# A change to a kernel

A Trainium2 kernel in raw Bass. Each change is traced through the code before it is run; then its result is given, and at the end why.

## The inputs

From the reference program:

~~~python
kernel_name = 'mk_flamingo_gated_d4_seqx_r8_9f570c'
~~~

The reference program's inputs, by name, type and shape:

~~~text
x: float32 [4, 512, 128]
ctx_1024: float32 [4, 154, 128]
mask_BxS2_bf1: bool [4, 154]
g_xattn: float32 [4]
g_ffn: float32 [4]
L0_xattn_Wq: float32 [128, 128]
L0_xattn_Wk: float32 [128, 128]
L0_xattn_Wv: float32 [128, 128]
L0_xattn_Wo: float32 [128, 128]
L0_xattn_q_norm_w: float32 [8]
L0_xattn_k_norm_w: float32 [8]
L0_ffn_gate_w: float32 [128, 8]
L0_ffn_gate_b: float32 [8]
L0_ffn_w1: float32 [8, 128, 512]
L0_ffn_b1: float32 [8, 512]
L0_ffn_w2: float32 [8, 512, 128]
L0_ffn_b2: float32 [8, 128]
L1_xattn_Wq: float32 [128, 1024]
L1_xattn_bq: float32 [1024]
L1_xattn_Wk: float32 [128, 1024]
L1_xattn_bk: float32 [1024]
L1_xattn_Wv: float32 [128, 1024]
L1_xattn_bv: float32 [1024]
L1_xattn_Wo: float32 [1024, 128]
L1_xattn_bo: float32 [128]
L1_xattn_ln_gamma: float32 [128]
L1_xattn_ln_beta: float32 [128]
L1_ffn_gate_w: float32 [128, 8]
L1_ffn_gate_up_w: float32 [8, 128, 512]
L1_ffn_down_w: float32 [8, 256, 128]
L2_xattn_Wq: float32 [128, 128]
L2_xattn_bq: float32 [128]
L2_xattn_Wk: float32 [128, 128]
L2_xattn_bk: float32 [128]
L2_xattn_Wv: float32 [128, 128]
L2_xattn_bv: float32 [128]
L2_xattn_Wo: float32 [128, 128]
L2_xattn_bo: float32 [128]
L2_ffn_w_ln1: float32 [128]
L2_ffn_Wq: float32 [128, 1024]
L2_ffn_Wkva: float32 [128, 48]
L2_ffn_Wkvb: float32 [16, 512]
L2_ffn_Wo: float32 [1024, 128]
L2_ffn_w_ln2: float32 [128]
L2_ffn_Wgate: float32 [128, 8]
L2_ffn_expert_bias: float32 [8]
L2_ffn_Wg: float32 [8, 128, 64]
L2_ffn_Wu: float32 [8, 128, 64]
L2_ffn_Wd: float32 [8, 64, 128]
L2_ffn_sWg: float32 [1, 128, 64]
L2_ffn_sWu: float32 [1, 128, 64]
L2_ffn_sWd: float32 [1, 64, 128]
L3_xattn_wq: float32 [8, 8]
L3_xattn_bq: float32 [8]
L3_xattn_wk: float32 [8, 8]
L3_xattn_bk: float32 [8]
L3_xattn_wv: float32 [8, 8]
L3_xattn_bv: float32 [8]
L3_xattn_wo: float32 [128, 128]
L3_xattn_bo: float32 [128]
L3_ffn_gate_w: float32 [16, 128]
L3_ffn_w_gate_up: float32 [16, 128, 128]
L3_ffn_w_down: float32 [16, 64, 128]
L3_ffn_shared_w_gate: float32 [352, 128]
L3_ffn_shared_w_up: float32 [352, 128]
L3_ffn_shared_w_down: float32 [128, 352]
L3_ffn_shared_gate_w: float32 [1, 128]
~~~

## The kernel

This version passes the check below. Parts that the changes do not touch are left out, as marked.

~~~python
from contextlib import ExitStack
import concourse.bass as bass
from concourse import mybir
import numpy as np
F32 = mybir.dt.float32
BF16 = mybir.dt.bfloat16
U8 = mybir.dt.uint8
ALU = mybir.AluOpType
ACT = mybir.ActivationFunctionType
X_AXIS = mybir.AxisListType.X
P = 128
D = 128
B = 4
SEQ = 512
QT = SEQ // P
# ... lines 16 to 30 left out
        self.ident = self.sb("ident", [P, P])
        self.identb = self.sb("identb", [P, P], BF16)
# ... lines 33 to 48 left out
        self.psum = ctx.enter_context(nc.psum_tensor("psum", [P, 8, 512], F32))
    def sb(self, name, shape, dt=F32):
        return self.ctx.enter_context(self.nc.sbuf_tensor(name, shape, dt))
# ... lines 52 to 67 left out
            def _(sp):
                sp.dma_start(ctx_rows[:], io["ctx"].rearrange("b (c p) d -> p (b c) d", p=KC)).then_inc(ctx_in, 16)
                xv = io["x"].rearrange("b (t p) d -> p (b t) d", p=P)
                for b in range(B):
                    sp.dma_start(core.resid[:, 4 * b:4 * b + 4, :], xv[:, 4 * b:4 * b + 4, :]).then_inc(x_in[b], 16)
                sp.dma_start(core.gate[:, 0:4], io["g_xattn"].partition_broadcast(P)).then_inc(gate_in, 16)
                sp.dma_start(core.gate[:, 4:8], io["g_ffn"].partition_broadcast(P)).then_inc(gate_in, 16)
# ... lines 75 to 108 left out
            def _(pe):
                pe.wait_ge(ctx_in, 16)
                pe.wait_ge(ident_made, 1)
                for k in range(2 * B):
                    last = nc.tensor.transpose(core.psum[:, k // 4, (k % 4) * KC:(k % 4 + 1) * KC],
                                               ctx_rows[:, k, :], core.ident[0:KC, 0:KC])
                last.then_inc(ctx_ps, 1)
            @block.scalar
            def _(act):
                for dst, src, sem, _ in loads:
                    act.dma_start(dst, src).then_inc(sem, 16)
                act.wait_ge(zeroed, len(core.padded))
                act.wait_ge(gate_in, 32)
                nc.scalar.activation(core.gate[:], core.gate[:], ACT.Tanh)
                act.wait_ge(ctx_ps, 1)
                for k in range(2):
                    nc.scalar.activation(core.ctxT[:, k * 4 * KC:(k + 1) * 4 * KC],
                                         core.psum[:, k, 0:4 * KC], ACT.Copy).then_inc(ctx_made, 1)
            @block.vector
            def _(dve):
                for n in range(NT):
                    if n % 4 == 0:
                        dve.wait_ge(x_in[n // 4], 16)
                    nc.vector.bn_stats(parts[:, n, :], core.resid[:, n, :]).then_inc(parts_made, 1)
                for n in range(NT):
                    dve.wait_ge(parts_made, n + 1)
                    last = nc.vector.bn_aggr(core.stat[:, n, :], parts[:, n, :])
                last.then_inc(parts_made, 1)
                dve.wait_ge(ctx_made, 2)
                dve.wait_ge(groups, 5)
                by_batch = core.ctxT[:].rearrange("p (b k) -> p b k", b=B)
                nc.vector.tensor_copy(core.ctxt[:, :, :, 0:CTX - P], by_batch[:, :, P:CTX].unsqueeze(2).to_broadcast([P, B, 4, CTX - P]))
                nc.vector.tensor_scalar(core.ctxp[:, :, 0:CTX], by_batch, 1.0, None, ALU.mult)
# ... lines 142 to 149 left out
    def step(self, ins):
        self.n += 1
        ins.then_inc(self.sem, 1)
        return self.n
    def done(self, n=None):
        self.eng.wait_ge(self.sem, at(self.trip, self.per, self.n if n is None else n))
    def close(self):
        assert self.n == self.per, f"{self.n} steps a trip, not {self.per}"
def rows_rstd(core, name, dve_sem, act_sem, rms=False):
# ... lines 159 to 174 left out
def wide_attention(core, L, w, gate, loaded, n_loads, late_loads, slots_out, slots_gate, grouped):
    nc, psum = core.nc, core.psum
# ... lines 177 to 181 left out
    H0, H1, OV, OUT = 4, 5, 6, 7
# ... lines 183 to 187 left out
    with ExitStack() as scope:
        def sb(name, shape, dt=F32):
            return scope.enter_context(nc.sbuf_tensor(f"{L}_{name}", shape, dt))
# ... lines 191 to 212 left out
        rows = got[:].rearrange("p (b t d) -> p b t d", b=2, d=D)
# ... lines 214 to 217 left out
        with nc.Block() as block:
            @block.sync
            def _(sp):
                sp.wait_ge(back[1], 16 * 2 * QT)
                for dst, src, sem, _ in late_loads:
                    sp.dma_start(dst, src).then_inc(sem, 16)
# ... lines 224 to 505 left out
            def _(dve):
                v = Steps(dve, s["vec"], 0, 0)
# ... lines 508 to 529 left out
                def value(b, i, bank):
# ... lines 531 to 533 left out
                    cols = slice((i % 2) * 512, (i % 2 + 1) * 512)
# ... lines 535 to 641 left out
def add_rows(core, v, b, src, gate, new, base=None):
    rb = core.resid[:, bass.ds(b * QT, QT), :].rearrange("p t d -> p (t d)") if base is None else base
    v.step(core.nc.vector.scalar_tensor_tensor(out=new[:].rearrange("p t d -> p (t d)"), in0=src,
                                               scalar=1.0 if gate is None else core.gate[:, gate:gate + 1],
                                               in1=rb, op0=ALU.mult, op1=ALU.add))
    v.done()
def keep_rows(core, v, b, new, parts, mv, dest=None):
# ... lines 649 to 667 left out
def narrow_attention(core, L, w, gate, kind, loaded, n_loads, late_loads=(), router=None, dispatch=None, pending=None):
    nc, psum = core.nc, core.psum
# ... lines 670 to 674 left out
    LANES, OUT, SUMS = 2, 6, 7
# ... lines 676 to 686 left out
    with ExitStack() as scope:
        def sb(name, shape, dt=F32):
            return scope.enter_context(nc.sbuf_tensor(f"{L}_{name}", shape, dt))
# ... lines 690 to 748 left out
        with nc.Block() as block:
# ... lines 750 to 802 left out
            def _(pool):
                pool.wait_ge(loaded, 16 * n_loads)
                if plain:
                    hm = core.hmask[:].rearrange("p (c j) -> p c j", c=NG).unsqueeze(3).to_broadcast([P, NG, NG, DK])
                    for dst, src in ((wkp[:].rearrange("p j d c -> p c j d"), w["wk"]), (wqp[:].rearrange("p j d c -> p c j d"), w["wq"]),
                                     (wvb[:].rearrange("p (c j) d -> p c j d", c=NG), w["wv"])):
                        nc.gpsimd.tensor_tensor(dst, src[:].unsqueeze(1).unsqueeze(1).to_broadcast([P, NG, NG, DK]), hm, ALU.mult).then_inc(s["prep"], 1)
                if masked:
                    nc.gpsimd.tensor_copy(wqp[:], w["wq"][:].rearrange("p (c j d) -> p j d c", c=NG, j=NG)).then_inc(s["prep"], 1)
                nc.gpsimd.memset(kc[:, :, CTX:KP], 0.0).then_inc(s["k_zero"], 1)
                nc.gpsimd.memset(k4[:], 0.0).then_inc(s["k_zero"], 1)
                if pending:
                    for b in (2, 3):
                        for x in range(2 * QT):
                            t, r = x // 2, x % 2
                            n = b * QT + t
                            nc.gpsimd.indirect_dma_start(out=got[:, b - 2, x * D:(x + 1) * D], out_offset=None, in_=pending.source,
                                                         in_offset=bass.IndirectOffsetOnAxis(core.slot_of[:, r, n:n + 1], 0)).then_inc(fetched[b], 16)
                if router:
                    router.constants(nc.gpsimd)
                if dispatch:
                    dispatch.constants(nc.gpsimd)
                    dispatch.scatter(nc.gpsimd, 0, first_rows, 0, dispatch.HOSTED)
                if not rope:
                    pool.wait_ge(s["bias"], 2)
                    for b in range(B):
                        pool.wait_ge(s["xn"], b + 1)
                        rows = core.resid[:, b * QT:(b + 1) * QT, :]
                        nc.gpsimd.tensor_tensor(rows, rows, gbo[:].unsqueeze(1).to_broadcast([P, QT, D]), ALU.add).then_inc(s["biased"], 1)
            @block.tensor
            def _(pe):
# ... lines 834 to 872 left out
                def first_scores(m):
# ... lines 874 to 886 left out
                    _, half, _, off, count, _ = unit(2 * m)
# ... lines 888 to 896 left out
                def scores(f, i0, i1):
                    if f >= B:
                        return
                    for i in range(i0, i1):
                        n = UNITS * f + i
                        _, half, h, off, count, bank = unit(n)
# ... lines 903 to 924 left out
                def max_rows(p):
                    pe.wait_ge(s["mx"], UNITS // 2 * (p + 1))
                    cols = negmax[:, p // 2 % 2, p % 2].rearrange("p j e -> p (j e)").rearrange("p (x t) -> p t x", t=QT)
# ... lines 928 to 1236 left out
            def _(dve):
                v = Steps(dve, s["vec"], 0, 0)
# ... lines 1239 to 1308 left out
                def rotated(x, rows, nt, root, cs, sn, wn, done):
# ... lines 1310 to 1332 left out
                    for t in range(nt):
                        nc.vector.tensor_tensor(xg[:, t, :, :, lo], ag[:, t, :, :, lo], bg[:, t, :, :, lo], ALU.subtract).then_inc(s[done], 1)
# ... lines 1335 to 1348 left out
                def maxima(f, i0, i1):
                    if f >= B:
                        return
                    for i in range(i0, i1):
                        n = UNITS * f + i
                        _, half, h, off, count, bank = unit(n)
                        if f >= 2 and i % 6 == 0:
                            dve.wait_ge(s["mt_ps"], 2 * (f - 2) + half + 1)
# ... lines 1357 to 1360 left out
                def normalised(b):
# ... lines 1362 to 1368 left out
                    for x in range(2):
                        cols = slice(x * 256, (x + 1) * 256)
                        nc.vector.tensor_tensor(oT[:, cols], ov[:, cols], rsum[:, cols], ALU.mult).then_inc(s["on"], 1)
# ... lines 1372 to 1386 left out
                dve.wait_ge(s["sd"], 1)
# ... lines 1388 to 1415 left out
                if not rope:
                    dve.wait_ge(s["bias_ps"], 1)
                    nc.vector.tensor_tensor(gbo[:], psum[:, OUT, 0:D], w["bo"][:], ALU.add).then_inc(s["bias"], 1)
# ... lines 1419 to 1463 left out
class Router:
    def __init__(self, core, scope, L, w, E, loaded, n_loads, extra=None, x1=None):
        self.core, self.nc, self.w, self.E = core, core.nc, w, E
        self.loaded, self.n_loads = loaded, n_loads
        self.extra, self.x1 = extra, x1
        self.NL = E + (extra == "sigmoid")
        self.s = {n: core.nc.alloc_semaphore(f"{L}_{n}") for n in (
            "var0", "sd0", "rconst", "xn", "xt_ps", "xt", "lg_ps", "lg", "gap", "th")}
        def sb(name, shape, dt=F32):
            return scope.enter_context(core.nc.sbuf_tensor(f"{L}_{name}", shape, dt))
# ... lines 1474 to 1478 left out
        self.eq = sb("eq", [P, QT, E])
        self.score = sb("score", [P, QT, E])
# ... lines 1481 to 1489 left out
    def spread(self, dve, v):
        core, s = self.core, self.s
        mean, var = core.stat[:, 0:QT, 0], core.stat[:, 0:QT, 1]
        if self.x1 is None:
            self.nc.vector.tensor_scalar(self.std0[:], var, LN_EPS, None, ALU.add).then_inc(s["var0"], 1)
        else:
            v.step(self.nc.vector.tensor_tensor(self.rstd0[:], mean, mean, ALU.mult))
            v.done()
            self.nc.vector.scalar_tensor_tensor(out=self.std0[:], in0=self.rstd0[:], scalar=LN_EPS, in1=var,
                                                op0=ALU.add, op1=ALU.add).then_inc(s["var0"], 1)
# ... lines 1500 to 1508 left out
    def front(self, dve, f, rows, rstd):
        nc, core, at0 = self.nc, self.core, 0 if rstd is self.rstd0 else f * QT
        for t in range(QT):
            n = f * QT + t
            if self.x1 is None:
                ins = nc.vector.tensor_scalar(rows[:, t, :], core.resid[:, n, :], core.stat[:, n, 0:1], rstd[:, at0 + t:at0 + t + 1],
                                              ALU.subtract, ALU.mult)
# ... lines 1516 to 1519 left out
    def rowsT(self, pe, f, rows, bank):
        pe.wait_ge(self.s["xn"], f + 1)
        for t in range(QT):
            last = self.nc.tensor.transpose(self.core.psum[:, bank, t * P:(t + 1) * P], rows[:, t, :], self.core.ident[:])
        last.then_inc(self.s["xt_ps"], 1)
    def rows_out(self, act, f, to, bank):
        act.wait_ge(self.s["xt_ps"], f + 1)
        self.nc.scalar.activation(to, self.core.psum[:, bank, :], ACT.Copy).then_inc(self.s["xt"], 1)
# ... lines 1528 to 1534 left out
    def best(self, dve, v, f, r, bank):
        nc, s, E, NL = self.nc, self.s, self.E, self.NL
# ... lines 1537 to 1552 left out
        v.step(nc.vector.tensor_tensor(self.eq[:], src, across(self.top[:, r, :]), ALU.is_equal))
        v.done()
        v.step(nc.vector.tensor_tensor(self.score[:], self.eq[:], revb, ALU.mult))
        v.done()
        v.step(nc.vector.tensor_reduce(self.pick[:], self.score[:], X_AXIS, ALU.max))
# ... lines 1558 to 1564 left out
        if self.extra == "sigmoid":
            v.step(nc.vector.tensor_copy(self.gap[:, 1, :], self.lg[:, :, E]))
        nc.vector.tensor_tensor(self.gap[:, 0, :], self.top[:, 0, :], self.top[:, 1, :], ALU.subtract).then_inc(s["gap"], 1)
    def root(self, act, f):
        act.wait_ge(self.s["gap"], f + 1)
        self.nc.scalar.activation(self.gap[:], self.gap[:], ACT.Tanh, scale=0.5).then_inc(self.s["th"], 1)
def experts(router, L, w, gate, units, loaded, n_loads, final=None):
    core, E, extra, x1 = router.core, router.E, router.extra, router.x1
# ... lines 1573 to 1587 stand in the diff
        xn = sb("xn", [P, QT, D])
# ... lines 1589 to 1601 stand in the diff
        parts = sb("parts", [P, QT, 6])
        mv = sb("mv", [P, QT, 2])
        half = sb("half", [P, 2, SEQ])
        hid = sb("hid", [P, 3, SEQ])
# ... lines 1606 to 1641 stand in the diff
                    if n % NU == 0:
                        pe.wait_ge(r["xt"], b + 1)
                    if n >= 2:
# ... lines 1645 to 1659 stand in the diff
                    pe.wait_ge(s["hid"], n + 1)
                    if u == 0 and b:
                        pe.wait_ge(s["outT"], b)
                    nc.tensor.matmul(psum[:, OUT, :], wd, hid[0:rows, n % 3, :], start=(u == 0), stop=(u == NU - 1)).then_inc(s["down"], 1)
                def turned(b):
                    pe.wait_ge(s["outT"], b + 1)
                    if b:
                        pe.wait_ge(s["sum" if final is None else "ready"], b)
                    for t in range(QT):
                        last = nc.tensor.transpose(psum[:, RESULT, t * P:(t + 1) * P], outT[:, t * P:(t + 1) * P], core.ident[:])
# ... lines 1670 to 1683 stand in the diff
                    if b + 1 < B:
                        if u == TURN:
                            rowsT(b + 1)
                        if u == LOGITS:
                            router.logits(pe, b + 1, xnT[(b + 1) % 2], ROUTE)
                        if u == SHARES:
                            sharesT(b + 1)
                turned(B - 1)
            @block.scalar
            def _(act):
                stats_s(act)
                act.wait_ge(loaded, 16 * n_loads)
                def rowsT(f):
                    if f >= 2:
                        act.wait_ge(s["up"], NU * (f - 1))
                    router.rows_out(act, f, xnT[f % 2][:], ROUTE)
                def silu(n):
                    rows = units[n % NU][2]
                    act.wait_ge(s["gate_up"], n + 1)
                    if n >= 2:
                        act.wait_ge(s["hid"], n - 1)
# ... lines 1705 to 1711 stand in the diff
                        act.wait_ge(s["out"], b)
                    nc.scalar.activation(outT[:], psum[:, OUT, :], ACT.Copy).then_inc(s["outT"], 1)
                router.root(act, 0)
                silu(0)
                shared(0)
                for n in range(1, B * NU):
                    b, u = n // NU, n % NU
                    silu(n)
                    if b and u == 0:
                        out(b - 1)
                    if b + 1 < B:
                        if u == TURN + 1:
                            rowsT(b + 1)
                        if u == TOP2 + 1:
                            router.root(act, b + 1)
                        if u == SHARES + 1:
                            shared(b + 1)
                out(B - 1)
            @block.vector
            def _(dve):
                v = Steps(dve, s["vec"], 0, 0)
# ... lines 1733 to 1737 left out
                    dve.wait_ge(r["xt_ps"], f)
                    router.front(dve, f, xn, core.rstd)
                def weights(f):
                    dve.wait_ge(r["th"], f + 1)
                    v.step(nc.vector.tensor_scalar(wt[:, 0, :], gap[:, 0, :], 0.5, 0.5, ALU.mult, ALU.add))
                    v.step(nc.vector.tensor_scalar(wt[:, 1, :], gap[:, 0, :], -0.5, 0.5, ALU.mult, ALU.add))
                    v.done()
# ... lines 1745 to 1765 stand in the diff
                    up = psum[0:rows, 2 * (n % 2) + 1, :]
                    dve.wait_ge(s["silu"], n + 1)
                    dve.wait_ge(s["up"], n + 1)
                    if n >= 3:
                        dve.wait_ge(s["down"], n - 2)
                    if col is None:
                        nc.vector.tensor_tensor(hid[0:rows, n % 3, :], sg[0:rows, n % 2, :], up, ALU.mult).then_inc(s["hid"], 1)
                        return
                    if n >= 2:
# ... lines 1775 to 1782 stand in the diff
                    if final is None:
                        if b:
                            dve.wait_ge(s["sum"], b)
                        nc.vector.tensor_tensor(acc[:].rearrange("p t d -> p (t d)"), rows,
                                                x1[:, b * QT:(b + 1) * QT, :].rearrange("p t d -> p (t d)"), ALU.add).then_inc(s["sum"], 1)
                        dve.wait_ge(s["sum"], b + 1)
                        update_rows(core, v, b, acc[:].rearrange("p t d -> p (t d)"), gate, new, parts, mv)
                    else:
                        if b >= 2:
                            dve.wait_ge(stored[b - 2], 16)
# ... lines 1793 to 1801 stand in the diff
                    product(n)
                    if b and u == 1:
                        finished(b - 1)
                    if b + 1 < B:
                        f = b + 1
                        if u == FRONT:
                            front(f)
                        if u == TOP1:
                            router.best(dve, v, f, 0, ROUTE)
                        if u == TOP2:
                            router.best(dve, v, f, 1, ROUTE)
# ... lines 1813 to 1815 left out
class Dispatch:
    GROUPS = ((0, 8), (8, 12), (12, 16))
    HOSTED = 5
    def __init__(self, core, scope, L, w, loaded, n_loads, capacity, slots_in, zeroed):
        self.core, self.nc, self.w = core, core.nc, w
        self.loaded, self.n_loads = loaded, n_loads
        self.E, self.capacity, self.slots_in, self.zeroed = 8, capacity, slots_in, zeroed
        self.slots = self.E * capacity
        self.s = {n: core.nc.alloc_semaphore(f"{L}_{n}") for n in (
            "const", "var", "sd", "xn", "xt_ps", "xt", "lg_ps", "lg", "cum", "gap", "rank_ps", "slot", "of", "spread")}
        E = self.E
        def sb(name, shape, dt=F32):
            return scope.enter_context(core.nc.sbuf_tensor(f"{L}_{name}", shape, dt))
# ... lines 1829 to 1833 left out
        self.before = sb("before", [P, 3, E], BF16)
# ... lines 1835 to 1840 left out
        self.pair = sb("pair", [P, 2, QT, D])
        self.rows = sb("rows", [P, QT, D])
        self.N_CONST = 2 * E + 3
    def constants(self, pool):
        s, E = self.s, self.E
        for e in range(E):
            pool.memset(self.rev[:, e:e + 1], float(E - e)).then_inc(s["const"], 1)
            pool.memset(self.first[:, e:e + 1], float(e * self.capacity - 1)).then_inc(s["const"], 1)
        pool.memset(self.before[:], 0.0).then_inc(s["const"], 1)
        pool.memset(self.tri[:], 1.0).then_inc(s["const"], 1)
        pool.iota(self.lane[:].rearrange("p r t -> p (r t)"), [[P, 2 * NT]], base=self.slots, channel_multiplier=1).then_inc(s["const"], 1)
        pool.wait_ge(s["const"], self.N_CONST)
        pool.affine_select(out=self.tri[:], in_=self.tri[:], compare_op=ALU.is_ge, fill=0.0, base=0,
                           pattern=[[1, P]], channel_multiplier=-1).then_inc(s["const"], 1)
    def spread(self, k):
        t0, t1 = self.GROUPS[k]
        self.nc.vector.tensor_scalar(self.core.std[:, t0:t1], self.core.stat[:, t0:t1, 1], LN_EPS, None, ALU.add).then_inc(self.s["var"], 1)
    def spread_root(self, act, k):
        t0, t1 = self.GROUPS[k]
        act.wait_ge(self.s["var"], k + 1)
        self.nc.scalar.activation(self.core.std[:, t0:t1], self.core.std[:, t0:t1], ACT.Sqrt).then_inc(self.s["sd"], 1)
    def front(self, dve, v, k, rows):
        t0, t1 = self.GROUPS[k]
        core = self.core
        dve.wait_ge(self.s["sd"], k + 1)
# ... lines 1866 to 1876 left out
    def rows_out(self, act, b, to, bank):
        act.wait_ge(self.s["xt_ps"], b + 1)
        self.nc.scalar.activation(to, self.core.psum[:, bank, :], ACT.Copy).then_inc(self.s["xt"], 1)
# ... lines 1880 to 1889 left out
        n, E = t1 - t0, self.E
# ... lines 1891 to 1893 left out
    def best(self, dve, v, k, lg, tmp):
        nc, s, E = self.nc, self.s, self.E
        t0, t1 = self.GROUPS[k]
        n = t1 - t0
        lg2, eq, score, oh, pick, top = tmp["lg2"], tmp["eq"], tmp["score"], tmp["oh"], tmp["pick"], tmp["top"]
# ... lines 1899 to 1902 left out
        dve.wait_ge(s["const"], self.N_CONST + 1)
# ... lines 1904 to 1930 left out
        nc.vector.tensor_tensor(self.gap[:, t0:t1], top[:, 0, :], top[:, 1, :], ALU.subtract).then_inc(s["gap"], 1)
    def ranks(self, pe, k, bank):
        t0, t1 = self.GROUPS[k]
        nc, E = self.nc, self.E
# ... lines 1935 to 1943 left out
        nc, s, E = self.nc, self.s, self.E
# ... lines 1945 to 1965 left out
    def scatter(self, pool, k, rows, t0, t1):
# ... lines 1967 to 1970 left out
        for n in range(first + t0, first + t1):
            for r in range(2):
                pool.indirect_dma_start(out=self.slots_in, out_offset=bass.IndirectOffsetOnAxis(self.to[:, r, n:n + 1], 0),
                                        in_=rows[:, n - first, :], in_offset=None).then_inc(self.s["spread"], 16)
# ... lines 1975 to 1987 left out
def sparse_experts(dispatch, L, w, loaded, n_loads, b2, slots_out):
    core, capacity, slots_in = dispatch.core, dispatch.capacity, dispatch.slots_in
    nc, psum = core.nc, core.psum
    E, NC = 8, 4
# ... lines 1992 to 1995 left out
    TURN, DOWN, UP = (0, 4), (1, 2), (5, 6, 7, 3)
    s = {n: nc.alloc_semaphore(f"{L}_{n}") for n in (
        "vec", "b2_in", "th", "st_ps", "st", "up", "hid", "down", "y", "stored")}
    rows_in = [nc.alloc_semaphore(f"{L}_rows_in{u}") for u in range(UNITS)]
    def last_unit(e):
        return (capacity * (e + 1) - 1) // SEQ
    with ExitStack() as scope:
        def sb(name, shape, dt=F32):
            return scope.enter_context(nc.sbuf_tensor(f"{L}_{name}", shape, dt))
# ... lines 2005 to 2010 left out
        hid = sb("hid", [P, 2, NC, capacity])
# ... lines 2012 to 2014 left out
        with nc.Block() as block:
            @block.sync
            def _(sp):
                sp.dma_start(b2b[:], b2.partition_broadcast(P)).then_inc(s["b2_in"], 16)
                sp.wait_ge(dispatch.s["spread"], 16 * 2 * NT)
                for u in range(UNITS):
                    sp.dma_start(xs[:, u], slots_in[u * SEQ:(u + 1) * SEQ, :].rearrange("(t p) d -> p t d", p=P)).then_inc(rows_in[u], 16)
                for e in range(E):
                    sp.wait_ge(s["y"], e + 1)
                    for m, n in TILES:
                        r0 = e * capacity + m * P
                        sp.dma_start(slots_out[r0:r0 + n, :], ys[0:n, e, m, :]).then_inc(s["stored"], 16)
                sp.wait_ge(s["stored"], 16 * E * len(TILES))
            @block.gpsimd
            def _(pool):
                dispatch.scatter(nc.gpsimd, 0, dispatch.pair[:].rearrange("p f t d -> p (f t) d"), dispatch.HOSTED, 2 * QT)
                dispatch.scatter(nc.gpsimd, 1, dispatch.rows, 0, QT)
                dispatch.scatter(nc.gpsimd, 2, xn, 0, QT)
            @block.tensor
            def _(pe):
# ... lines 2035 to 2041 left out
                def up(e):
                    pe.wait_ge(s["st"], last_unit(e) + 1)
                    for c in range(NC):
                        n = NC * e + c
                        if n >= len(UP):
                            pe.wait_ge(s["hid"], n - len(UP) + 1)
                        nc.tensor.matmul(psum[:, UP[n % len(UP)], 0:capacity], w["w1"][:, e, c * P:(c + 1) * P],
                                         xsT[:, e * capacity:(e + 1) * capacity], start=True, stop=True).then_inc(s["up"], 1)
                def down(e):
                    pe.wait_ge(s["hid"], NC * (e + 1))
# ... lines 2052 to 2057 left out
                    last.then_inc(s["down"], 1)
# ... lines 2059 to 2075 left out
            def _(act):
                dispatch.spread_root(act, 2)
                dispatch.rows_out(act, 3, xnT[:], 3)
                act.wait_ge(dispatch.s["gap"], 3)
                nc.scalar.activation(dispatch.gap[:], dispatch.gap[:], ACT.Tanh, scale=0.5).then_inc(s["th"], 1)
                for e in range(E):
                    for c in range(NC):
                        n = NC * e + c
                        act.wait_ge(s["up"], n + 1)
                        if c == 0 and e >= 2:
                            act.wait_ge(s["down"], e - 1)
                        nc.scalar.activation(hid[:, e % 2, c, :], psum[:, UP[n % len(UP)], 0:capacity], ACT.Relu,
                                             bias=w["b1"][:, e, c:c + 1]).then_inc(s["hid"], 1)
            @block.vector
            def _(dve):
                v = Steps(dve, s["vec"], 0, 0)
# ... lines 2092 to 2121 left out
class Grouped:
# ... lines 2123 to 2125 left out
        self.core, self.nc, self.w = core, core.nc, w
        self.loaded, self.n_loads = loaded, n_loads
        self.E, self.slots_in, self.zeroed = 8, slots_in, zeroed
        self.s = {n: core.nc.alloc_semaphore(f"{L}_{n}") for n in (
            "const", "var", "sd", "xn", "xt_ps", "xt", "lg_ps", "lg", "cum", "gap", "rank_ps", "rank", "slot", "table", "spread")}
        E, n = self.E, 2 * QT
        def sb(name, shape, dt=F32):
            return scope.enter_context(core.nc.sbuf_tensor(f"{L}_{name}", shape, dt))
        self.rev = sb("rev", [P, E])
        self.step = sb("step", [P, E])
# ... lines 2136 to 2154 left out
        s, E = self.s, self.E
# ... lines 2156 to 2166 left out
    def spread(self, k):
        t0 = 2 * QT * k
        own = slice(t0, t0 + 2 * QT)
        self.nc.vector.tensor_scalar(self.core.std[:, own], self.core.stat[:, own, 1], LN_EPS, None, ALU.add).then_inc(self.s["var"], 1)
# ... lines 2171 to 2175 left out
        core, k = self.core, b // 2
# ... lines 2177 to 2203 left out
    def best(self, dve, v, k, r, bank):
        nc, s, E, n = self.nc, self.s, self.E, 2 * QT
        lg, lg2, eq, score = (self.work[:, x * n * E:(x + 1) * n * E].rearrange("p (t e) -> p t e", e=E) for x in range(4))
# ... lines 2207 to 2234 left out
        nc, E, n = self.nc, self.E, 2 * QT
# ... lines 2236 to 2244 left out
        nc, s, E, n = self.nc, self.s, self.E, 2 * QT
# ... lines 2246 to 2272 left out
        nc, E, R = self.nc, self.E, self.ROOM
# ... lines 2274 to 2305 left out
def grouped_experts(grouped, L, w, gate, loaded, n_loads, slots_out):
    core, nc, slots_in = grouped.core, grouped.core.nc, grouped.slots_in
    psum, g = core.psum, grouped.s
    TILES, F = grouped.TILES, 256
    GROUPS, QUADS = 2, (grouped.TILES + 3) // 4
    STEPS = TILES + 3
    ADD_AT = (11, 12, 13, 19, 20, 21)
    TURN, UP, HT, Y, ROUTE = 0, (1, 2), (3, 4), (5, 6), 7
# ... lines 2314 to 2316 left out
    stored = [nc.alloc_semaphore(f"{L}_stored{q}") for q in range(GROUPS * QUADS)]
# ... lines 2318 to 2322 left out
    with ExitStack() as scope:
        def sb(name, shape, dt=F32):
            return scope.enter_context(nc.sbuf_tensor(f"{L}_{name}", shape, dt))
# ... lines 2326 to 2330 left out
        hid = sb("hid", [P, 3, F])
# ... lines 2332 to 2338 left out
        with nc.Block() as block:
            @block.sync
            def _(sp):
                def loads(k):
                    sp.wait_ge(g["spread"], 16 * 4 * QT * (k + 1))
                    for q in range(k * QUADS, (k + 1) * QUADS):
                        r0 = (q % QUADS) * SEQ
                        m = in_quad(q)
                        sp.dma_start(xs[:, q, 0:m, :], slots_in[k][r0:r0 + m * P, :].rearrange("(t p) d -> p t d", p=P)).then_inc(rows_in[q], 16)
                def stores(k, q0, q1):
                    for q in range(k * QUADS + q0, k * QUADS + q1):
                        r0 = (q % QUADS) * SEQ
                        m = in_quad(q)
                        sp.wait_ge(s["y"], q + 1)
                        sp.dma_start(slots_out[k][r0:r0 + m * P, :].rearrange("(t p) d -> p t d", p=P), ys[:, q % 3, 0:m, :]).then_inc(stored[q], 16)
                loads(0)
                stores(0, 0, QUADS - 2)
                loads(1)
                stores(0, QUADS - 2, QUADS)
                stores(1, 0, QUADS)
                for q in range(QUADS, 2 * QUADS):
                    sp.wait_ge(stored[q], 16)
            @block.gpsimd
            def _(pool):
                grouped.scatter(nc.gpsimd, 1, xn[:].rearrange("p b t d -> p (b t) d"), 0, 2 * QT)
                for q in range(QUADS):
                    pool.wait_ge(stored[q], 16)
                for b in range(2):
                    for x in range(2 * QT):
                        t, r = x // 2, x % 2
                        if x and r == 0:
                            pool.wait_ge(back[b], 16 * x)
                        n = b * QT + t
                        nc.gpsimd.indirect_dma_start(out=got[:, b, x * D:(x + 1) * D], out_offset=None, in_=slots_out[0],
                                                     in_offset=bass.IndirectOffsetOnAxis(grouped.to[:, r, n:n + 1], 0)).then_inc(back[b], 16)
            @block.tensor
            def _(pe):
# ... lines 2376 to 2383 left out
                def up(i):
# ... lines 2385 to 2398 left out
                def down(i):
# ... lines 2400 to 2430 left out
            def _(act):
# ... lines 2432 to 2438 left out
                def silu(i):
# ... lines 2440 to 2469 left out
                v = Steps(dve, s["vec"], 0, 0)
# ... lines 2471 to 2474 left out
                    nc.vector.tensor_tensor(hid[:, i % 3, :], sg[:, i % 2, :], psum[:, UP[i % len(UP)], F:2 * F], ALU.mult).then_inc(s["hid"], 1)
# ... lines 2476 to 2519 left out
def causal_attention(core, L, w, x1, loaded, n_loads, router):
    nc, psum = core.nc, core.psum
# ... lines 2522 to 2529 left out
    TURN, VAL, IN = 4, 6, 7
# ... lines 2531 to 2545 left out
    with ExitStack() as scope:
        def sb(name, shape, dt=F32):
            return scope.enter_context(nc.sbuf_tensor(f"{L}_{name}", shape, dt))
# ... lines 2549 to 2600 left out
        with nc.Block() as block:
# ... lines 2602 to 2793 left out
            def _(act):
# ... lines 2795 to 2800 left out
                nc.scalar.activation(wkT[:, :, 0:R], psum[:, 1, 0:NQUAD * R].rearrange("p (c r) -> p c r", r=R), ACT.Copy).then_inc(s["wt"], 1)
# ... lines 2802 to 2804 left out
                nc.scalar.activation(wqnT[:].rearrange("p c d -> p (c d)"), psum[:, 0, :], ACT.Copy).then_inc(s["wt"], 1)
# ... lines 2806 to 2810 left out
                nc.scalar.activation(wvo[:].rearrange("p c d -> p (c d)"), psum[:, 6, :], ACT.Copy).then_inc(s["wvo"], 1)
# ... lines 2812 to 2853 left out
                def values(q):
# ... lines 2855 to 2857 left out
                    nc.scalar.activation(oT[:, q % NQUAD, :], psum[:, VAL, :], ACT.Copy).then_inc(s["o"], 1)
# ... lines 2859 to 2873 left out
            def _(dve):
                stats_v(dve)
                v = Steps(dve, s["vec"], 0, 0)
# ... lines 2877 to 2941 left out
                dve.wait_ge(s["const"], 5)
# ... lines 2943 to 2976 left out
def build(nc, io):
    with ExitStack() as ctx:
        core = Core(nc, ctx)
        loads, late_loads, layers = [], [], []
        def load(L, w, sem, name, shape, src, dt=F32, dst=None):
# ... lines 2982 to 2992 left out
            (late_loads if late else loads).append((w[name][:] if dst is None else dst(w[name]), src, sem, len(layers)))
# ... lines 2994 to 3001 left out
        L, w, sem = "L0x", {}, core.sem("L0x_loaded")
# ... lines 3003 to 3015 left out
        layers.append(lambda router, a=a: narrow_attention(core, a[0], a[1], 0, "rope", a[2], a[3],
                                                           [x for x in loads if 0 < x[3]], None, router))
        L, w, sem = "L0f", {}, core.sem("L0f_loaded")
# ... lines 3019 to 3022 left out
        core.arena = core.sb("expert_arena", [P, 2 * 8 * 512])
        core.arena_used = 0
# ... lines 3025 to 3035 left out
        layers.append((lambda early, a=a: Dispatch(core, early, a[0], a[1], a[2], a[3], CAPACITY, a[5], a[7]),
                       lambda dispatch, a=a: sparse_experts(dispatch, a[0], a[1], a[2], a[3], a[4], a[6])))
        L, w, sem = "L1x", {}, core.sem("L1x_loaded")
        n0 = len(loads) + len(late_loads)
        core.projections = core.sb("projections", [P, 4, H * 64])
        for k, n in enumerate(("q", "k", "v")):
# ... lines 3042 to 3053 left out
        layers.append(lambda router, a=a: wide_attention(core, a[0], a[1], 1, a[2], a[3], late_loads, slots_out, 4, router))
        L, w, sem = "L1f", {}, core.sem("L1f_loaded")
# ... lines 3056 to 3060 left out
        core.spare = w["gu"], w["dn"]
# ... lines 3062 to 3065 left out
        for x in group_in:
            loads.append((x.rearrange("(t p) d -> p t d", p=P), core.zero[:].unsqueeze(1).to_broadcast([P, Grouped.TILES, D]),
                          group_zeroed, len(layers)))
        layers.append((lambda early, a=a: Grouped(core, early, a[0], a[1], a[2], a[3], a[4], a[6]),
                       lambda grouped, a=a: grouped_experts(grouped, a[0], a[1], 5, a[2], a[3], a[5])))
        L, w, sem = "L2x", {}, core.sem("L2x_loaded")
# ... lines 3072 to 3081 left out
        core.padded.append(w["mask"])
        w["pad"] = pad
        a = (L, w, sem, len(loads) + len(late_loads) - n0)
        layers.append(lambda router, a=a: narrow_attention(core, a[0], a[1], 2, "mask", a[2], a[3], pending=Pending(group_out[1], 5)))
        layers.append(None)
        x1 = core.sb("x1", [P, NT, D])
        L, w, sem = "L2a", {}, core.sem("L2a_loaded")
# ... lines 3089 to 3097 left out
        L, w, sem = "L2f", {}, core.sem("L2f_loaded")
        n0 = len(loads) + len(late_loads)
        load(L, w, sem, "gate", [P, 8], io["L2_ffn_Wgate"])
        load(L, w, sem, "gate_b", [P, 8], io["L2_ffn_expert_bias"].partition_broadcast(P))
        load(L, w, sem, "ln2", [P, D], io["L2_ffn_w_ln2"].partition_broadcast(P))
        load(L, w, sem, "wg", [P, 9, 64], io["L2_ffn_Wg"].rearrange("e c i -> c e i"), dst=lambda x: x[:, 0:8, :])
        load(L, w, sem, "wg", [P, 9, 64], io["L2_ffn_sWg"].rearrange("e c i -> c e i"), dst=lambda x: x[:, 8:9, :])
        load(L, w, sem, "wu", [P, 9, 64], io["L2_ffn_Wu"].rearrange("e c i -> c e i"), dst=lambda x: x[:, 0:8, :])
        load(L, w, sem, "wu", [P, 9, 64], io["L2_ffn_sWu"].rearrange("e c i -> c e i"), dst=lambda x: x[:, 8:9, :])
        load(L, w, sem, "wd", [P, 5, D], io["L2_ffn_Wd"].rearrange("(a e) i d -> (e i) a d", e=2), dst=lambda x: x[:, 0:4, :])
# ... lines 3108 to 3115 stand in the diff
                       lambda router, a=a2: experts(router, a[0], a[1], 6, a[4], a[2], a[3])))
        L, w, sem = "L3x", {}, core.sem("L3x_loaded")
        n0 = len(loads) + len(late_loads)
        for n in ("q", "k", "v"):
            load(L, w, sem, "w" + n, [P, 8], io[f"L3_xattn_w{n}"])
        regrouped(L, w, sem, "wo", D, io["L3_xattn_wo"])
        for n in ("q", "k"):
# ... lines 3123 to 3127 left out
        layers.append(lambda router, a=a: narrow_attention(core, a[0], a[1], 3, "plain", a[2], a[3], (), router))
        L, w, sem = "L3f", {}, core.sem("L3f_loaded")
# ... lines 3130 to 3133 left out
        load(L, w, sem, "wg", [P, 16, 64], gu[:, :, 0:64])
        load(L, w, sem, "wu", [P, 16, 64], gu[:, :, 64:128])
        load(L, w, sem, "wd", [P, 8, D], io["L3_ffn_w_down"].rearrange("(a e) i d -> (e i) a d", e=2))
# ... lines 3137 to 3141 left out
        items = [pair(w["wg"], w["wu"], w["wd"], i) for i in range(8)]
        widths = [P, P, 96]
        items += [(w["swg"][:, k * P:k * P + m], w["swu"][:, k * P:k * P + m], m, 16, w["swd"][0:m, k, :]) for k, m in enumerate(widths)]
        a = (L, w, sem, len(loads) + len(late_loads) - n0, items)
        layers.append((lambda early, a=a: Router(core, early, a[0], a[1], 16, a[2], a[3], extra="sigmoid"),
                       lambda router, a=a: experts(router, a[0], a[1], 7, a[4], a[2], a[3], io["out"])))
        setup(core, io, [x for x in loads if x[3] == 0])
# ... lines 3149 to 3155 left out
def kernel(**inputs):
    import concourse.bacc as _bacc
    from concourse.bass_utils import run_bass_kernel_spmd as _run
    c = {k: np.asarray(v) for k, v in inputs.items()}
# ... lines 3160 to 3216 left out
~~~

## The check

Each version is built for the chip and then run in the instruction-level simulator with its race detector on. The run must end, and the outputs must be finite and agree with the reference within bounds. A version can fail by a data race, a semaphore race, a deadlock, NaN or inf, wrong values, a read of memory that it has not written, or a refusal by the build. The simulator fills memory that was never written with NaN and refuses most reads of bytes that still belong to an earlier tile.

## Change 1, to the kernel above

~~~diff
--- before.py
+++ after.py
@@ -1573,15 +1573,18 @@
     nc, psum = core.nc, core.psum
     NC = E + (extra == "sigmoid")
     NU = len(units)
-    SPREAD, RESULT, OUT, ROUTE = 4, 5, 6, 7
+    RESULT, OUT, ROUTE = 5, 6, 7
     FRONT, TURN, LOGITS, TOP1 = 0, 0, 1, 2
     TOP2, WEIGHTS, SHARES = (3, 5, 6) if NU >= 8 else (2, 3, 3)
     s = {n: nc.alloc_semaphore(f"{L}_{n}") for n in (
-        "var", "sd", "vec", "gate_up", "up", "silu", "spread", "hid", "down", "outT", "out", "const", "sel", "ready",
+        "var", "sd", "vec", "gate_up", "up", "silu", "hid", "down", "outT", "out", "ready",
         "share", "share_ps", "shares", "sum")}
+    cols = sorted({x[3] for x in units if x[3] is not None})
+    spread_in = {c: nc.alloc_semaphore(f"{L}_spread_in{c}") for c in cols}
     stored = [nc.alloc_semaphore(f"{L}_stored{b}") for b in range(B)]
     r, oh, eq, score, gap = router.s, router.oh, router.eq, router.score, router.gap
-    K3 = 3 * NC
+    first_use = {c: [x[3] for x in units].index(c) for c in cols}
+    last_use = {c: max(u for u, x in enumerate(units) if x[3] == c) for c in cols}
     with ExitStack() as scope:
         def sb(name, shape, dt=F32):
             return scope.enter_context(nc.sbuf_tensor(f"{L}_{name}", shape, dt))
@@ -1589,13 +1592,8 @@
         xnT = [router.xnT, sb("xnT1", [P, SEQ])]
         wt = sb("wt", [P, 2, QT])
         comb = sb("comb", [P, QT, NC])
-        rest = sb("rest", [P, 2, QT, NC])
-        split = sb("split", [P, QT, 3, NC], BF16)
-        shares = sb("shares", [K3, 2, SEQ], BF16)
-        identb = sb("identb", [P, P], BF16)
-        picked = sb("picked", [K3, 2, NC])
-        wide = sb("wide", [K3, NC, 64], BF16)
-        alone = sb("alone", [K3, P], BF16)
+        shares = sb("shares", [NC, 2, SEQ])
+        wide = sb("wide", [P, 2, len(cols), SEQ])
         acc = sb("acc", [P, QT, D])
         new = sb("new", [P, QT, D])
         last_rows = [new, sb("new1", [P, QT, D])] if final is not None else []
@@ -1606,36 +1604,43 @@
         sg = sb("sg", [P, 2, SEQ])
         outT = sb("outT", [P, SEQ])
         stats_v, stats_s = rows_rstd(core, L, s["var"], s["sd"], rms=x1 is not None)
-        n_const = 3 + (extra == "sigmoid")
+        def wide_of(b, c):
+            return wide[:, b % 2, cols.index(c), :]
         with nc.Block() as block:
             @block.sync
             def _(sp):
+                def spread(f):
+                    sp.wait_ge(s["shares"], f + 1)
+                    for c in sorted(cols, key=first_use.get):
+                        if f:
+                            sp.wait_ge(spread_in[c], 16 * f)
+                        if f >= 2:
+                            sp.wait_ge(s["hid"], NU * (f - 2) + last_use[c] + 1)
+                        held = 1 if c == E else 2
+                        sp.dma_start(wide_of(f, c), shares[c:c + held, f % 2, :].unsqueeze(1).to_broadcast([held, P // held, SEQ])).then_inc(spread_in[c], 16)
+                def store(b):
+                    sp.wait_ge(s["ready"], b + 1)
+                    sp.dma_start(final[b].rearrange("(t p) d -> p t d", p=P), last_rows[b % 2][:]).then_inc(stored[b], 16)
+                spread(0)
+                for f in range(1, B):
+                    if final is not None and f >= 2:
+                        store(f - 2)
+                    spread(f)
                 if final is not None:
-                    for b in range(B):
-                        sp.wait_ge(s["ready"], b + 1)
-                        sp.dma_start(final[b].rearrange("(t p) d -> p t d", p=P), last_rows[b % 2][:]).then_inc(stored[b], 16)
+                    for b in range(B - 2, B):
+                        store(b)
                     for b in range(B):
                         sp.wait_ge(stored[b], 16)
-            @block.gpsimd
-            def _(pool):
-                nc.gpsimd.tensor_copy(identb[:], core.ident[:]).then_inc(s["const"], 1)
-                nc.gpsimd.tensor_tensor(picked[:, 0, :], core.ident[0:K3, 0:NC], core.ident[0:K3, NC:2 * NC], ALU.add).then_inc(s["sel"], 1)
-                pool.wait_ge(s["sel"], 1)
-                nc.gpsimd.tensor_tensor(picked[:, 1, :], picked[:, 0, :], core.ident[0:K3, 2 * NC:K3], ALU.add).then_inc(s["const"], 1)
-                pool.wait_ge(s["const"], 2)
-                nc.gpsimd.tensor_copy(wide[:], picked[:, 1, :].unsqueeze(2).to_broadcast([K3, NC, 64])).then_inc(s["const"], 1)
-                if extra == "sigmoid":
-                    nc.gpsimd.tensor_copy(alone[:], picked[:, 1, E:E + 1].to_broadcast([K3, P])).then_inc(s["const"], 1)
             @block.tensor
             def _(pe):
                 def rowsT(f):
+                    pe.wait_ge(s["shares"], f)
                     pe.wait_ge(r["gap"], f)
                     router.rowsT(pe, f, xn, ROUTE)
                 def sharesT(f):
                     pe.wait_ge(s["share"], f + 1)
                     for t in range(QT):
-                        last = nc.tensor.matmul(psum[0:K3, ROUTE, t * P:(t + 1) * P], split[:, t].rearrange("p k e -> p (k e)"), identb[:],
-                                                start=True, stop=True)
+                        last = nc.tensor.transpose(psum[0:NC, ROUTE, t * P:(t + 1) * P], comb[:, t, :], core.ident[:])
                     last.then_inc(s["share_ps"], 1)
                 def up(n):
                     b, (wg, wu, rows, _, _) = n // NU, units[n % NU]
@@ -1645,15 +1650,6 @@
                         pe.wait_ge(s["hid"], n - 1)
                     nc.tensor.matmul(psum[0:rows, 2 * (n % 2), :], wg, xnT[b % 2][:], start=True, stop=True).then_inc(s["gate_up"], 1)
                     nc.tensor.matmul(psum[0:rows, 2 * (n % 2) + 1, :], wu, xnT[b % 2][:], start=True, stop=True).then_inc(s["up"], 1)
-                def spread(n):
-                    b, (_, _, rows, col, _) = n // NU, units[n % NU]
-                    if n % NU == 0:
-                        pe.wait_ge(s["shares"], b + 1)
-                    if n:
-                        pe.wait_ge(s["hid"], n)
-                    if col is not None:
-                        sel = alone[:, 0:rows] if col == E else wide[:, col:col + 2, :].rearrange("p e i -> p (e i)")
-                        nc.tensor.matmul(psum[0:rows, SPREAD, :], sel, shares[:, b % 2, :], start=True, stop=True).then_inc(s["spread"], 1)
                 def down(n):
                     b, u = n // NU, n % NU
                     _, _, rows, _, wd = units[u]
@@ -1670,14 +1666,11 @@
                     last.then_inc(s["out"], 1)
                 pe.wait_ge(loaded, 16 * n_loads)
                 up(0)
-                pe.wait_ge(s["const"], n_const)
                 sharesT(0)
-                spread(0)
                 for n in range(B * NU):
                     b, u = n // NU, n % NU
                     if n + 1 < B * NU:
                         up(n + 1)
-                        spread(n + 1)
                     if b and u == 0:
                         turned(b - 1)
                     down(n)
@@ -1705,7 +1698,10 @@
                     nc.scalar.activation(sg[0:rows, n % 2, :], psum[0:rows, 2 * (n % 2), :], ACT.Silu).then_inc(s["silu"], 1)
                 def shared(f):
                     act.wait_ge(s["share_ps"], f + 1)
-                    nc.scalar.activation(shares[:, f % 2, :], psum[0:K3, ROUTE, :], ACT.Copy).then_inc(s["shares"], 1)
+                    if f >= 2:
+                        for c in cols:
+                            act.wait_ge(spread_in[c], 16 * (f - 1))
+                    nc.scalar.activation(shares[:, f % 2, :], psum[0:NC, ROUTE, :], ACT.Copy).then_inc(s["shares"], 1)
                 def out(b):
                     act.wait_ge(s["down"], NU * (b + 1))
                     if b:
@@ -1745,21 +1741,12 @@
                     v.step(nc.vector.tensor_tensor(eq[:], oh[:, 0, :, :], across(wt[:, 0, :]), ALU.mult))
                     v.step(nc.vector.tensor_tensor(score[:], oh[:, 1, :, :], across(wt[:, 1, :]), ALU.mult))
                     v.done()
+                    if f:
+                        dve.wait_ge(s["share_ps"], f)
                     if extra == "sigmoid":
                         v.step(nc.vector.tensor_scalar(comb[:, :, E], gap[:, 1, :], 0.5, 0.5, ALU.mult, ALU.add))
-                    v.step(nc.vector.tensor_tensor(comb[:, :, 0:E], eq[:], score[:], ALU.add))
-                    v.done()
-                    if f:
-                        dve.wait_ge(s["share_ps"], f)
-                    v.step(nc.vector.tensor_copy(split[:, :, 0, :], comb[:]))
-                    v.done()
-                    v.step(nc.vector.tensor_tensor(rest[:, 0], comb[:], split[:, :, 0, :], ALU.subtract))
-                    v.done()
-                    v.step(nc.vector.tensor_copy(split[:, :, 1, :], rest[:, 0]))
-                    v.done()
-                    v.step(nc.vector.tensor_tensor(rest[:, 1], rest[:, 0], split[:, :, 1, :], ALU.subtract))
-                    v.done()
-                    nc.vector.tensor_copy(split[:, :, 2, :], rest[:, 1]).then_inc(s["share"], 1)
+                        v.done()
+                    nc.vector.tensor_tensor(comb[:, :, 0:E], eq[:], score[:], ALU.add).then_inc(s["share"], 1)
                 def product(n):
                     u = n % NU
                     _, _, rows, col, _ = units[u]
@@ -1775,8 +1762,9 @@
                         dve.wait_ge(s["hid"], n - 1)
                     v.step(nc.vector.tensor_tensor(half[0:rows, n % 2, :], sg[0:rows, n % 2, :], up, ALU.mult))
                     v.done()
-                    dve.wait_ge(s["spread"], n // NU * GATED + gated(u) + 1)
-                    nc.vector.tensor_tensor(hid[0:rows, n % 3, :], half[0:rows, n % 2, :], psum[0:rows, SPREAD, :], ALU.mult).then_inc(s["hid"], 1)
+                    b = n // NU
+                    dve.wait_ge(spread_in[col], 16 * (b + 1))
+                    nc.vector.tensor_tensor(hid[0:rows, n % 3, :], half[0:rows, n % 2, :], wide_of(b, col)[0:rows, :], ALU.mult).then_inc(s["hid"], 1)
                 def finished(b):
                     dve.wait_ge(s["out"], b + 1)
                     rows = psum[:, RESULT, :]
@@ -1793,9 +1781,6 @@
                         nc.vector.scalar_tensor_tensor(out=last_rows[b % 2][:].rearrange("p t d -> p (t d)"), in0=rows, scalar=core.gate[:, gate:gate + 1],
                                                        in1=core.resid[:, b * QT:(b + 1) * QT, :].rearrange("p t d -> p (t d)"),
                                                        op0=ALU.mult, op1=ALU.add).then_inc(s["ready"], 1)
-                GATED = sum(x[3] is not None for x in units)
-                def gated(u):
-                    return sum(x[3] is not None for x in units[:u])
                 weights(0)
                 for n in range(B * NU):
                     b, u = n // NU, n % NU
@@ -3108,8 +3093,8 @@
         load(L, w, sem, "wd", [P, 5, D], io["L2_ffn_sWd"][0], dst=lambda x: x[0:64, 4, :])
         def pair(wg, wu, wd, i):
             return (wg[:, 2 * i:2 * i + 2, :].rearrange("p e i -> p (e i)"), wu[:, 2 * i:2 * i + 2, :].rearrange("p e i -> p (e i)"), P, 2 * i, wd[:, i, :])
-        items = [pair(w["wg"], w["wu"], w["wd"], i) for i in range(4)]
-        items.append((w["wg"][:, 8, :], w["wu"][:, 8, :], 64, None, w["wd"][0:64, 4, :]))
+        items = [(w["wg"][:, 8, :], w["wu"][:, 8, :], 64, None, w["wd"][0:64, 4, :])]
+        items += [pair(w["wg"], w["wu"], w["wd"], i) for i in range(4)]
         a2 = (L, w, sem, len(loads) + len(late_loads) - n0, items)
         layers.append(lambda router, a=a: causal_attention(core, a[0], a[1], x1, a[2], a[3], router))
         layers.append((lambda early, a=a2: Router(core, early, a[0], a[1], 8, a[2], a[3], extra="one", x1=x1),
~~~

### Trace

1. Hunks in order.
 - Constants: SPREAD bank 4 is dropped. Semaphores "spread", "const" and "sel" go. One `spread_in[c]` per gated column arrives, with `cols`, `first_use`, `last_use`.
 - Buffers: `rest`, `split`, `identb`, `picked`, `alone` go. `shares` becomes fp32 `[NC, 2, SEQ]`, `wide` fp32 `[P, 2, len(cols), SEQ]`.
 - Sync block: `spread(f)` broadcasts `shares` into `wide` by DMA, interleaved with `store`.
 - The gpsimd block is removed.
 - Tensor: `rowsT` gains a wait on "shares". `sharesT` becomes transposes of `comb`. The spread matmuls and the "const" wait go.
 - Scalar: `shared` waits on `spread_in` from f = 2 and copies NC rows.
 - Vector: `weights` loses the three-way split; `product` reads `wide` in SBUF. `GATED`/`gated` go.
 - `build`: the L2 shared unit (column None, 64 rows) moves to the front.

2. Real numbers. L2 has 5 units with columns None, 0, 2, 4, 6, so NC = 8, 4 `cols`, `first_use` 1..4. L3 has 8 pairs plus three units with column 16, so NC = 17, 9 `cols`, NU = 11, `last_use[16]` = 10. No printed line still names K3, SPREAD, `split`, `alone` or `picked`.

3. Is the DMA's layout right? `shares[c:c + held, f % 2, :].unsqueeze(1).to_broadcast([held, P // held, SEQ])` gives for held = 2 row p → expert c + p // 64, as the pair's weights concatenate two 64-wide experts. For c = 16, held = 1 and all 128 rows carry the sigmoid share, row 16 of 17. Both sides hold 128·512 elements. The source moves over partitions in dim 0 only; its middle dim has step 0. The Trainium skill's DMA page warns of later dims that step whole partitions and of repeated destination elements; neither applies, and that page says a source may repeat. The destination is `[128, 512]` and the source has three dims; whether the builder demands equal shapes is not printed. That stays a residual risk.

4. Does the transpose write what `shared` reads? `comb[:, t, :]` is 128 × NC, and `core.ident[:]` is 128 × 128 fp32. Output `psum[0:NC, ROUTE, t * P:(t + 1) * P]` for t = 0..3 fills 512 fp32 columns, one bank. Nothing accumulates, so each transpose clearing the bank's bits is harmless. `shared` copies `psum[0:NC, ROUTE, :]` after "share_ps" f + 1. Values remain fp32, so precision does not fall against the former bf16 split.

5. Is `comb` complete and safe? `weights(f)` now waits "share_ps" ≥ f before its first write to `comb`, so PE has finished reading batch f − 1. For sigmoid, column E is stepped and `v.done()` follows; then the 0:E write raises "share". For "one", NC = E, so the last instruction covers every column. `eq` and `score` were finished by the earlier `v.done()`. The last add has no `done` after it, so could a later `best` overwrite `eq` while it is read? The next batch's gated product waits `spread_in[col]`, which follows shares, share_ps and share; in L2 that is unit 1, and TOP1 is 2. That closes it.

6. ROUTE bank. The removed matmul spread used to make PE wait "shares" b + 1. Its replacement is `pe.wait_ge(s["shares"], f)` in `rowsT`. `rowsT(1)` at n = 0 needs shares 1, the ACT copy of batch 0; `rowsT(3)` at n = 2·NU needs 3. No ROUTE write by the next batch's transpose meets an ACT read. `shared(0)` is issued before the ACT loop, so this wait cannot stall on itself.

7. `shares` slots. ACT writes slot f % 2. For f = 2 it waits `16 * (f - 1)` = 16 on every `spread_in`, meaning the slot 0 DMAs of f = 0 have landed. For f = 3 it waits 32. SP issues the DMA only after "shares" f + 1.

8. `wide` slots. At f = 2, SP waits "hid" ≥ last_use + 1, the last batch 0 product on that column: L3 column 0 needs 1, column 16 needs 11. At f = 3 column 16 needs 22. Then `product` waits `16 * (b + 1)`. Can different increments meet those waits? `if f: sp.wait_ge(spread_in[c], 16 * f)` keeps one DMA in flight per semaphore, which is what the DMA page's warning about shared semaphores asks for. It closes.

9. Deadlock through SP's order in L3: spread(0), spread(1), store(0), spread(2), store(1), spread(3), store(2), store(3).
 - store(0) waits "ready" 1, raised by `finished(0)` at b = 1, u = 1. The products before it need spread(1), already issued.
 - spread(2) needs shares 3; ACT issues `shared(2)` at b = 1, u = 7, with its waits of 16 met by spread(0).
 - store(1) needs ready 2 at b = 2, u = 1, which needs spread(2). spread(3) then feeds b = 3.
 - `finished(2)` waits `stored[0]`, issued long before.
 No cycle.

10. L2, middle trip b = 1. PE at u = 3: `up` of u = 4 is issued before `sharesT(2)`, so ACT's silu for u = 4 precedes `shared(2)` at SHARES + 1 = 4. `weights(2)` presumably stands in the lines left out after TOP2. The first product of batch 2 is ungated and needs no share. `down` with u = 0 has `start=True` on 64 contraction rows and writes all 128 output partitions of OUT, so the later units accumulate over a complete start.

11. PE without the spread waits: `up(n)` still waits "hid" n − 1 and `down(n)` "hid" n + 1, so the gate/up banks and the three `hid` slots keep their own guards (`down` n − 2 before a `hid` write, "hid" n − 1 before `half`). The "const" waits guarded only deleted tiles; `core.ident` is made in setup.

12. Operands of the new product: `half[0:rows]` and `wide_of(b, col)[0:rows, :]` both start at partition 0 in SBUF, same quadrant. `wide` has all 128 rows written, so the 96-row unit reads written bytes.

13. Space. L3 adds 36864 + 4096 bytes and drops 544 + 408 + 2048 + 256 + 136 + 2176 + 256 = 5824, a growth of 35136 bytes a partition. The visible experts scope is then about 65 KiB, and persistent weights are partly left out, so no total forms. Seven more semaphores arrive in net; their total and any freeing are left out too.

14. Weighing: every new hazard found has its wait. The riskiest new access is the DMA overwriting `wide` for f ≥ 2, closed by `sp.wait_ge(s["hid"], NU * (f - 2) + last_use[c] + 1)`. The open risks belong to the build: 34 KiB more SBUF, more semaphores, and a DMA with unlike dims. No printed line shows any of them failing, so the forecast is a pass.

Verdict before the run: it passes the check (chance of passing: 79 in 100).

### Result

The version passed the check. It also gave the right result on a Trainium2 chip.

## Why change 1 passed

A near version failed with a data race:

~~~text
PsumBankConflict: PSUM bank conflict (core 0): PE WRITE(psum) and the earlier Activation READ(psum) both use PSUM bank 7, partitions 0-31, and nothing orders them: the earlier instruction is Activation instruction #1144 and engine PE is only synchronized with Activation instructions through #1143.
Prior Instruction I-14839 : ACT Activation wait:S[L2f_share_ps]>=1 out=[dt.float32@L2f_shares_set:[[1024, 8], [1, 512]]] in=[dt.float32@psum_set+3584:[[4096, 8], [1, 512]], 0, 1, 0] func=ActivationFunctionType.Copy  update:S[L2f_shares]++1
[cut]
~~~

From that version to this one:

~~~diff
--- before.py
+++ after.py
@@ -1635,4 +1635,5 @@
             def _(pe):
                 def rowsT(f):
+                    pe.wait_ge(s["shares"], f)
                     pe.wait_ge(r["gap"], f)
                     router.rowsT(pe, f, xn, ROUTE)
~~~

PSUM bank 7 (`ROUTE`) was the easiest place to break. `shared(0)` reads it on ScalarE, and `rowsT(1)` writes it from TensorE at n = 0.

In the earlier kernel, `spread(n)` on TensorE held `pe.wait_ge(s["shares"], b + 1)`, and `spread(0)` ran before the loop. The change deletes that function. In L2 it also puts the ungated unit first, so the "hid" 1 awaited by `down(0)` no longer depends on any share. The "gap" and "xn" waits do not include the copy either. The new `pe.wait_ge(s["shares"], f)` in `rowsT` restores the order: `rowsT(1)` waits for 1, the copy's own increment.

The near version lacks just that line. Its message names the ScalarE copy that waits for `L2f_share_ps` ≥ 1 and raises `L2f_shares`, which is `shared(0)`, and says that TensorE is synchronized only through the instruction before it. The TensorE instruction is not named; it is likely the transpose of `rowsT(1)`.

In L3 the first unit is gated, so "hid" 1 already follows `spread_in` and hence "shares".

The deciding rule is in the message and on the Trainium skill's PSUM page: two engines on one bank and quadrant must be ordered, whatever the addresses.

The trace in hindsight. Step 6 decided it: it names the removed wait, its replacement in `rowsT`, and the counts 1 and 3. It does not say why L2 in particular needs the line: its first unit is ungated.

One rough figure: step 13's "about 65 KiB" recounts to 68016 bytes, 66.4 KiB; its growth of 35136 bytes and net seven semaphores are right.

The pass settles the doubts of steps 3 and 13: the DMA with unlike dims builds, and SBUF and semaphores suffice. Step 10 guessed where `weights(2)` stands, in left-out lines.

To carry over. When a change deletes a TensorE step or puts a unit without that dependency first, list the waits it carried and check that every later write to a reused PSUM bank still waits for the ScalarE read of it.
